# A change to a kernel

A Trainium2 kernel in raw Bass. Each change is traced through the code before it is run; then its result is given, and at the end why.

## The inputs

The reference program's inputs, by name, type and shape:

~~~text
x: float32 [4, 512, 512]
ctx_1024: float32 [4, 512, 256]
L0_xattn_in_proj_w: float32 [512, 256]
L0_xattn_conv_w: float32 [512, 4]
L0_xattn_conv_b: float32 [512]
L0_xattn_x_proj_w: float32 [48, 512]
L0_xattn_dt_proj_w: float32 [512, 16]
L0_xattn_dt_proj_b: float32 [512]
L0_xattn_A_log: float32 [512, 16]
L0_xattn_D: float32 [512]
L0_ffn_lut: float32 [16]
L0_ffn_gate_idx: int32 [1376, 512]
L0_ffn_up_idx: int32 [1376, 512]
L0_ffn_down_idx: int32 [512, 1376]
~~~

## The kernel

This version passes the check below. Parts that the changes do not touch are left out, as marked.

~~~python
from contextlib import ExitStack
import concourse.bass as bass
import concourse.mybir as mybir
ALU = mybir.AluOpType
ACT = mybir.ActivationFunctionType
AX = mybir.AxisListType
F32 = mybir.dt.float32
F16 = mybir.dt.float16
I32 = mybir.dt.int32
I16 = mybir.dt.int16
P = 128
EPS = 1e-5
def after(eng, sem, count):
    if isinstance(count, int) and count <= 0:
        return
    eng.wait_ge(sem, count)
def settled(eng, sem):
    eng.sem_inc(sem, 1)
def mamba_ffn(nc, ctx_t, x, win_t, conv_w, conv_b, xproj_t, dt_t, dt_b, a_log, d_skip, lut, idx, out):
    NB, DM, L = ctx_t.shape
    DI = win_t.shape[1]
    DS = a_log.shape[1]
    DR = dt_t.shape[0]
    KC = conv_w.shape[1]
    NX = xproj_t.shape[1]
    NLUT = lut.shape[0]
    HID = x.shape[2]
    F = idx.shape[1]
    INTER = 1376
    KT = HID // P
    ET = DI // P
    KM = DM // P
    LT = L // P
    JT = -(-INTER // P)
    TC = 256
    CT = TC // P
    NCH = NB * L // TC
    UP0 = KT * INTER
    DN0 = 2 * KT * INTER
    PIECES = 8
    PW = F // (NB * PIECES)
    NPAIR = NLUT // 2
    ACT_AFF = [4, 3, 3, 3, 3, 4, 4, 4]
    POOL_AFF = [NPAIR - n for n in ACT_AFF]
    SLOTS = 4
    AHEAD = 2
    GR = 4
    NG = DS // GR
    assert F == NB * PIECES * PW and F == DN0 + JT * HID and L == CT * P * 2
    assert NX == DR + 2 * DS
    def rows(j):
        return min(P, INTER - j * P)
    def proj_bank(b, et):
        return bank[(0, 1, 6, 7)[et] if isinstance(b, int) and b == 0 else et % 2]
    def pairs(b, s, share):
        return b * sum(share) + s // PIECES * sum(share) + sum(share[:s % PIECES])
    def dram(name, shape):
        return nc.dram_tensor(name, shape, F32, kind="Internal").ap()
    dd_d = dram("dd_scratch", [NCH, P, 2, ET, TC])
    b_d = dram("b_scratch", [NCH, DS, TC])
    ct_d = dram("ct_scratch", [NCH, P, CT, DS])
    ud_d = dram("ud_scratch", [NCH, CT, P, DI])
    gz_d = dram("gz_scratch", [NCH, CT, P, L])
    ctx = ExitStack()
    with ctx:
        def sem(name):
            return ctx.enter_context(nc.semaphore(name))
        def sb(name, shape, dt=F32):
            return ctx.enter_context(nc.sbuf_tensor(name, shape, dt))
        bank = [ctx.enter_context(nc.psum_tensor(f"bank{i}", [P, 512], F32)) for i in range(8)]
# ... lines 71 to 80 left out
        def sa(name, shape, dt=F32):
            return ctxA.enter_context(nc.sbuf_tensor(name, shape, dt))
# ... lines 83 to 115 left out
        def sB(name, shape, dt=F32):
            return ctxB.enter_context(nc.sbuf_tensor(name, shape, dt))
        dd = sB("dd", [P, 2, 2, ET, TC])
        b_rows = sB("b_rows", [P, 2, GR, TC])
        ct = sB("ct", [P, 2, CT, DS])
        init = sB("init", [P, CT, DI])
        dec = sB("dec", [P, SLOTS, ET, TC])
        db = sB("db", [P, SLOTS, ET, TC])
        h = sB("h", [P, SLOTS, ET, TC])
        h_last = sB("h_last", [P, DS, ET])
        acc = sB("acc", [P, CT, DI])
# ... lines 127 to 129 left out
        xn = sB("xn", [P, CT, HID])
        xt_hi = sB("xt_hi", [P, KT, TC], F16)
        xt_lo = sB("xt_lo", [P, KT, TC], F16)
        g_tanh = sB("g_tanh", [P, 2, TC])
        u_gate = sB("u_gate", [P, 2, 2, TC])
        q_gate = sB("q_gate", [P, 2, 2, TC])
        h_hi = sB("h_hi", [P, JT + 1, TC], F16)
        h_lo = sB("h_lo", [P, JT + 1, TC], F16)
        out_sb = sB("out_sb", [P, CT, HID])
        stats2 = sB("stats2", [P, CT, 6])
# ... lines 140 to 150 left out
        S = {name: sem(name) for name in names}
# ... lines 152 to 166 left out
        JG = -(-JT // 2)
        @block.sync
        def _(sp):
            sp.dma_start(lut_in[:], lut.rearrange("(a n) -> a n", a=1).partition_broadcast(P)
                         .rearrange("p a n -> p (a n)")).then_inc(S["lut_loaded"], 16)
            def load_ctx(b):
                sp.dma_start(ctx_sb[:], ctx_t[bass.ds(b, 1)].rearrange("a (k p) l -> p (a k) l", p=P))\
                    .then_inc(S["ctx_loaded"], 16)
            def load_x(b):
                sp.dma_start(x_sb[:], x[bass.ds(b, 1)].rearrange("a (s p) h -> p (a s) h", p=P))\
                    .then_inc(S["xa_loaded"], 16)
            def load_idx(b, s):
                sp.dma_start(idx_sb[:, s % 2, :], idx[:, bass.ds(b * (PIECES * PW) + s * PW, PW)])\
                    .then_inc(idx_loaded[s % 2], 16)
            def half_view(d, b, hf):
                return d[bass.ds(b * 2 + hf, 1)]
            def store_ud(b, tts):
                for tt in tts:
                    sp.wait_ge(S["ud_free"], b * LT + tt + 1)
                    settled(sp, S["passed_sp"])
                    sp.dma_start(half_view(ud_d, b, tt // CT)[:, tt % CT].rearrange("a p e -> p (a e)"),
                                 ud_st[:, tt % 2, :]).then_inc(ud_stored[tt % 2], 16)
            def store_gz(b, sts):
                for st in sts:
                    sp.wait_ge(S["gz_st_ready"], b * LT + st + 1)
                    settled(sp, S["passed_sp"])
                    for hf in range(2):
                        sp.dma_start(
                            half_view(gz_d, b, hf)[:, :, :, st * P:(st + 1) * P].rearrange("a c p s -> p (a c) s"),
                            gz_st[:, st % 2, hf * CT:(hf + 1) * CT, :]).then_inc(gz_stored[st % 2], 16)
            def store_dd(b, et):
                sp.wait_ge(S["sp_ready"], b * ET + et + 1)
                settled(sp, S["passed_sp"])
                dst = dd_d[bass.ds(b * 2, 2)]
                for i, src in enumerate((e_relu, e_ln)):
                    sp.dma_start(dst[:, :, i, et, :].rearrange("c p t -> p c t"),
                                 src[:, et, :].rearrange("p (c t) -> p c t", t=TC)).then_inc(S["dd_stored"], 16)
            load_ctx(0)
            sp.dma_start(win_sb[:], win_t.rearrange("(k p) e -> p k e", p=P)).then_inc(S["win_loaded"], 16)
# ... lines 206 to 214 left out
            def load_dd(c, par):
                sp.dma_start(dd[:, par], dd_d[bass.ds(c, 1)].rearrange("a p k t l -> p (a k) t l"))\
                    .then_inc(dd_loaded[par], 16)
                sp.dma_start(ct[:, par], ct_d[bass.ds(c, 1)].rearrange("a p c n -> p (a c) n"))\
                    .then_inc(dd_loaded[par], 16)
            def load_b(c, g):
                sp.dma_start(b_rows[:, g % 2],
                             b_d[bass.ds(c, 1), g * GR:(g + 1) * GR, :].partition_broadcast(P)
                             .rearrange("p a n t -> p (a n) t")).then_inc(b_loaded[g % 2], 16)
            def load_init(c):
                sp.dma_start(init[:], ud_d[bass.ds(c, 1)].rearrange("a c p e -> p (a c) e"))\
                    .then_inc(S["init_loaded"], 16)
            def load_end(c):
                sp.dma_start(gz[:], gz_d[bass.ds(c, 1)].rearrange("a c p e -> p (a c) e"))\
                    .then_inc(S["gz_loaded"], 16)
                sp.dma_start(x_in[:], x.rearrange("b (v c p) h -> (b v) p c h", p=P, c=CT)[bass.ds(c, 1)]
                             .rearrange("a p c h -> p (a c) h")).then_inc(S["x_loaded"], 16)
            def batch(b, last=False):
                for s in range(PIECES):
                    if not (last and s + 4 >= PIECES):
                        sp.wait_ge(S["cast_ready"], b * PIECES + s + 3)
                        settled(sp, S["passed_sp"])
                        load_idx(b, s + 4)
                    if s == 0 and not last:
                        sp.wait_ge(S["xp_ready"], b * ET + ET)
                        settled(sp, S["passed_sp"])
                        load_ctx(b + 1)
                    if s == 1:
                        sp.wait_ge(S["xdbl_sb_ready"], b + 1)
                        settled(sp, S["passed_sp"])
                        sp.dma_start(b_d[bass.ds(b * 2, 2)].rearrange("c n t -> n c t"),
                                     xdbl_sb[DR:DR + DS, :].rearrange("n (c t) -> n c t", t=TC))\
                            .then_inc(S["b_stored"], 16)
                    if s == 2:
                        if not last:
                            sp.wait_ge(S["zn_ready"], b * LT + LT)
                            settled(sp, S["passed_sp"])
                            load_x(b + 1)
                        sp.wait_ge(S["ct_ready"], b + 1)
                        settled(sp, S["passed_sp"])
                        for hf in range(2):
                            sp.dma_start(half_view(ct_d, b, hf).rearrange("a p c n -> p (a c) n"),
                                         ct_st[:, hf * CT:(hf + 1) * CT, :]).then_inc(S["ct_stored"], 16)
                    if s == 3 and last:
                        sp.wait_ge(S["dd_stored"], b * (ET * 32))
                        for i in range(2):
                            sp.wait_ge(ud_stored[i], b * (LT * 8))
                        sp.wait_ge(S["b_stored"], NB * 16)
                        sp.wait_ge(S["ct_stored"], NB * 32)
                        sp.wait_ge(S["v_ready"], NB * ET)
                        sp.wait_ge(S["zn_ready"], NB * LT)
                        load_dd(0, 0)
                        load_b(0, 0)
                        load_b(0, 1)
                        load_init(0)
                    if s == 4:
                        store_ud(b, (0, 1))
                    if s == 5:
                        store_ud(b, (2, 3))
                        store_dd(b, 0)
                    if s == 6:
                        store_gz(b, (0, 1))
                        store_dd(b, 1)
                    if s == 7:
                        store_gz(b, (2, 3))
                        store_dd(b, 2)
                        store_dd(b, 3)
            batch(0)
            with sp.Fori(1, NB - 1) as b:
                batch(b)
            batch(NB - 1, last=True)
            for i in range(2):
                sp.wait_ge(ud_stored[i], NB * LT * 8)
# ... lines 288 to 293 left out
            def store(f):
                for tt in range(CT):
                    sp.wait_ge(S["out_ready"], CT + f * CT + tt + 1)
                    settled(sp, S["passed_sp"])
                    sp.dma_start(out.rearrange("b (v c p) h -> (b v c) p h", p=P, c=CT)[bass.ds(f * CT + tt, 1)]
                                 .rearrange("a p h -> p (a h)"), out_sb[:, tt, :]).then_inc(out_stored[tt], 16)
            def chunk(c, par, more=True, end=True, fin=True):
                if more:
                    after(sp, S["exp_done"], c * DS * ET)
                    settled(sp, S["passed_sp"])
# ... lines 304 to 308 left out
                for g in range(2, NG):
                    sp.wait_ge(S["db_done"], c * DS + (g - 1) * GR)
                    settled(sp, S["passed_sp"])
                    load_b(c, g)
                    if g == 2 and end:
                        sp.wait_ge(S["x1_ready"], c * 2)
                        settled(sp, S["passed_sp"])
                        load_end(c)
                    if g == 2 and more:
                        sp.wait_ge(S["stt_done"], c * DS * CT + CT)
                        settled(sp, S["passed_sp"])
                        load_init(c + 1)
                if fin:
                    store(c - 2)
                if more:
                    for g in range(2):
                        sp.wait_ge(S["db_done"], c * DS + (g + NG - 1) * GR)
                        settled(sp, S["passed_sp"])
                        load_b(c + 1, g)
# ... lines 328 to 332 left out
            chunk(NCH - 2, 0)
            chunk(NCH - 1, 1, more=False)
            store(NCH - 2)
            store(NCH - 1)
# ... lines 337 to 339 left out
        def _(pool):
# ... lines 341 to 348 left out
            pool.wait_ge(S["setup"], 1)
            def piece(b, s):
                pool.wait_ge(S["bit0_ready"], b * PIECES + s + 1)
                after(pool, S["level"], b * PIECES + s - 1)
                for j in range(ACT_AFF[s % PIECES], NPAIR):
                    settled(pool, S["passed_pool"])
                    pool.tensor_scalar(pair[:, s % 2, j, :], bit0[:, s % 2, :], lut_d[:, j:j + 1],
                                       lut_s[:, 2 * j:2 * j + 1], ALU.mult, ALU.add).then_inc(S["pairs_pool"], 1)
            def low_part(b, s):
                pool.wait_ge(S["whi_ready"], b * PIECES + s + 1)
                cols = bass.ds(b * (PIECES * PW) + s * PW, PW)
                pool.tensor_tensor(w_lo[:, cols], pair[:, s % 2, 0, :], w_hi[:, cols], ALU.subtract)\
                    .then_inc(S["wlo_ready"], 1)
            def z_scales(b):
                pool.wait_ge(S["zstat"], b * 6 + 6)
                after(pool, S["zn_ready"], b * LT)
                pool.tensor_tensor(zsc[:, 2, :], zsc[:, 0, :], half[:], ALU.pow).then_inc(S["zpow"], 1)
                pool.wait_ge(S["zpow"], b * 2 + 1)
                settled(pool, S["passed_pool"])
                pool.tensor_scalar(zsc[:, 3, :], zsc[:, 2, :], 0.5, 1.0, ALU.mult, ALU.mult)\
                    .then_inc(S["zpow"], 1)
            def z_half(b):
                pool.wait_ge(S["zpow"], b * 2 + 2)
                after(pool, S["gzt_ready"], b * LT)
                for st in range(LT):
                    settled(pool, S["passed_pool"])
                    pool.tensor_scalar(zn[:, st, :], x_sb[:, st, :], zsc[:, 1, st:st + 1], zsc[:, 3, st:st + 1],
                                       ALU.add, ALU.mult).then_inc(S["zn_ready"], 1)
            def delta(b, et):
                pool.wait_ge(S["lnt_ready"], b * ET + et + 1)
                pool.tensor_tensor(e_relu[:, et, :], e_ln[:, et, :], e_relu[:, et, :], ALU.add)\
                    .then_inc(S["delta_ready"], 1)
                pool.wait_ge(S["delta_ready"], b * ET + et + 1)
                pool.tensor_tensor(e_ln[:, et, :], e_relu[:, et, :], u_sb[:, et, :], ALU.mult)\
                    .then_inc(S["sp_ready"], 1)
            def batch(b, last=False, late=0):
                for s in range(PIECES):
                    if s or not isinstance(b, int) or b:
                        low_part(b, s - 1)
                    if not (last and s == PIECES - 1):
                        piece(b, s + 1)
                    if s == 0:
                        z_scales(b)
                    if s == 1:
                        z_half(b)
                    if s >= 4 + late:
                        delta(b, s - 4 - late)
                    if s == PIECES - 1 and late:
                        delta(b, ET - 1)
            piece(0, 0)
            batch(0, late=1)
            with pool.Fori(1, NB - 1) as b:
                batch(b)
            batch(NB - 1, last=True)
            low_part(NB - 1, PIECES - 1)
            pool.wait_ge(S["wlo_ready"], NB * PIECES)
            pool.sem_inc(S["phase_a"], 1)
            pool.wait_ge(S["phase_a"], 4)
            def state(c, par, n):
                if n == 0:
                    pool.wait_ge(dd_loaded[par], c * 16 + (32 if par == 0 else 16))
                if n % GR == 0:
                    g = n // GR
                    pool.wait_ge(b_loaded[g % 2], c * (NG // 2 * 16) + 16 * (g // 2 + 1))
                after(pool, S["scan_done"], c * (DS * ET) + (n - SLOTS + 1) * ET)
                pool.tensor_tensor(
                    db[:, n % SLOTS], dd[:, par, 1], b_rows[:, (n // GR) % 2, n % GR:n % GR + 1, :].to_broadcast([P, ET, TC]),
                    ALU.mult).then_inc(S["db_done"], 1)
            def normal(f):
                pool.wait_ge(S["fin_stat"], f * 4 + 4)
                after(pool, S["xn_ready"], f * CT)
                pool.tensor_tensor(nsc[:, 2, :], nsc[:, 0, :], half[:, 0:CT], ALU.pow).then_inc(S["npow"], 1)
                pool.wait_ge(S["npow"], f * 2 + 1)
                settled(pool, S["passed_pool"])
                pool.tensor_scalar(nsc[:, 3, :], nsc[:, 2, :], 256.0, 1.0, ALU.mult, ALU.mult)\
                    .then_inc(S["npow"], 1)
                pool.wait_ge(S["npow"], f * 2 + 2)
                after(pool, S["xnt_ready"], f * 2)
            def normal_rows(f, par):
                for tt in range(CT):
                    settled(pool, S["passed_pool"])
                    pool.tensor_scalar(xn[:, tt, :], x1[:, par, tt, :], nsc[:, 1, tt:tt + 1], nsc[:, 3, tt:tt + 1],
                                       ALU.add, ALU.mult).then_inc(S["xn_ready"], 1)
            def gated(f, g):
                two = 2 if g < JT // 2 else 1
                rp = rows(2 * g)
                slot = g % 2
                pool.wait_ge(S["q_ready"], f * JT + 2 * g + two)
                pool.wait_ge(S["us_ready"], f * JT + 2 * g + two)
                pool.tensor_tensor(u_gate[0:rp, slot, 0:two, :], q_gate[0:rp, slot, 0:two, :],
                                   u_gate[0:rp, slot, 0:two, :], ALU.mult).then_inc(S["hs_ready"], 1)
            def gated_low(f, g):
                two = 2 if g < JT // 2 else 1
                rp = rows(2 * g)
                slot = g % 2
                pool.wait_ge(S["hhi_ready"], f * 6 + g + 1)
                if g == 0:
                    after(pool, S["dn_ready"], f * CT)
                pool.tensor_tensor(h_lo[0:rp, 2 * g:2 * g + two, :], u_gate[0:rp, slot, 0:two, :],
                                   h_hi[0:rp, 2 * g:2 * g + two, :], ALU.subtract).then_inc(S["hlo_ready"], 1)
            def ffn(f, par, m):
                if m == 1:
                    normal(f)
                    normal_rows(f, par)
                if m >= 8 and m % 2 == 0 and m <= DS:
                    gated(f, (m - 8) // 2)
                    if m == DS:
                        gated(f, JG - 1)
                if m >= 9 and m % 2 == 1 and m <= DS + 1:
                    gated_low(f, (m - 9) // 2)
                    if m == DS + 1:
                        gated_low(f, JG - 1)
            def chunk(c, par, ssm=True, more=True, prev=True, rest=True):
                for n in range(DS):
                    if ssm and n + AHEAD < DS:
                        state(c, par, n + AHEAD)
                    if more and n + AHEAD >= DS:
                        state(c + 1, 1 - par, n + AHEAD - DS)
                    if rest:
                        ffn(c - 2, par, DS + n)
                    if prev:
                        ffn(c - 1, 1 - par, n)
            for n in range(AHEAD):
                state(0, 0, n)
            chunk(0, 0, prev=False, rest=False)
            chunk(1, 1, rest=False)
            with pool.Fori(1, NCH // 2 - 1) as p:
                for par in range(2):
                    chunk(p * 2 + par, par)
            chunk(NCH - 2, 0)
            chunk(NCH - 1, 1, more=False)
            chunk(NCH, 0, ssm=False, more=False)
            chunk(NCH + 1, 1, ssm=False, more=False, prev=False)
        @block.scalar
        def _(act):
# ... lines 484 to 492 left out
            act.wait_ge(S["pad_zero"], ET)
            def piece(b, s):
                act.wait_ge(S["bit0_ready"], b * PIECES + s + 1)
                after(act, S["level"], b * PIECES + s - 1)
                for j in reversed(range(ACT_AFF[s % PIECES])):
                    if j == 0:
                        after(act, S["wlo_ready"], b * PIECES + s - 1)
                    act.activation(pair[:, s % 2, j, :], bit0[:, s % 2, :], ACT.Identity, scale=lut_d[:, j:j + 1],
                                   bias=lut_s[:, 2 * j:2 * j + 1]).then_inc(S["pairs_act"], 1)
            def narrow(b, s):
                act.wait_ge(idx_loaded[s % 2], b * (PIECES * 8) + 16 * (s // 2) + 16)
                after(act, S["masks_ready"], b * (3 * PIECES) + 3 * (s - 1))
                act.copy(idx16[:, s % 2, :], idx_sb[:, s % 2, :]).then_inc(S["cast_ready"], 1)
            def high_part(b, s):
                act.wait_ge(S["level"], b * PIECES + s + 1)
                act.copy(w_hi[:, bass.ds(b * (PIECES * PW) + s * PW, PW)], pair[:, s % 2, 0, :])\
                    .then_inc(S["whi_ready"], 1)
            def pad(b, et):
                act.wait_ge(S["xp_ready"], b * ET + et + 1)
                after(act, S["v_ready"], b * ET)
                act.copy(xpad[:, et, KC - 1:], proj_bank(b, et)[:]).then_inc(S["xpad_ready"], 1)
            def gate_u(b, et):
                act.wait_ge(S["v_ready"], b * ET + et + 1)
                after(act, S["lnt_ready"], b * ET)
                after(act, S["gz_ready"], b * LT)
                act.activation(e_exp[:, et, :], bank[2 + et][:], ACT.Identity, scale=0.5,
                               bias=cb_half[:, et:et + 1]).then_inc(S["vhalf_ready"], 1)
                act.activation(v_tanh[:, et, :], bank[2 + et][:], ACT.Tanh, scale=0.5,
                               bias=cb_half[:, et:et + 1]).then_inc(S["vhalf_ready"], 1)
            def z_tanh(b, st):
                act.wait_ge(S["zn_ready"], b * LT + st + 1)
                act.wait_ge(S["u_ready"], b * ET + ET)
                act.activation(v_tanh[:, st, :], zn[:, st, :], ACT.Tanh).then_inc(S["ztanh_ready"], 1)
            def low_rank(b):
                act.wait_ge(S["xdbl_ready"], b + 1)
                after(act, S["b_stored"], b * 16)
                after(act, S["ctt_ready"], b)
                act.copy(xdbl_sb[:], bank[4][0:NX, :]).then_inc(S["xdbl_sb_ready"], 1)
            def soft(b, et):
                act.wait_ge(S["dt_ready"], b * ET + et + 1)
                if et == 0:
                    after(act, S["dd_stored"], b * (ET * 32))
                act.activation(e_exp[:, et, :], bank[et % 2][:], ACT.Abs, bias=vec[:, 1, et:et + 1])\
                    .then_inc(S["eabs_ready"], 1)
                act.activation(e_relu[:, et, :], bank[et % 2][:], ACT.Relu, bias=vec[:, 1, et:et + 1])\
                    .then_inc(S["erelu_ready"], 1)
                act.wait_ge(S["eabs_ready"], b * ET + et + 1)
                act.activation(e_exp[:, et, :], e_exp[:, et, :], ACT.Exp, scale=-1.0)\
                    .then_inc(S["eexp_ready"], 1)
            def log(b, et):
                act.wait_ge(S["t_ready"], b * ET + et + 1)
                act.activation(e_ln[:, et, :], e_ln[:, et, :], ACT.Ln).then_inc(S["ln_ready"], 1)
            def c_rows(b):
                act.wait_ge(S["ctt_ready"], b + 1)
                after(act, S["ct_stored"], b * 32)
                act.copy(ct_st[:], bank[5][:, 0:LT * NX].rearrange("p (t k) -> p t k", k=NX)[:, :, DR + DS:NX])\
                    .then_inc(S["ct_ready"], 1)
            def ud_out(b, tt):
                act.wait_ge(S["ud_ready"], b * LT + tt + 1)
                after(act, ud_stored[tt % 2], b * 32 + 16 * (tt // 2))
                act.copy(ud_st[:, tt % 2, :], bank[6 + tt % 2][:]).then_inc(S["ud_free"], 1)
            def gz_out(b, st):
                act.wait_ge(S["gzt_ready"], b * LT + st + 1)
                after(act, gz_stored[st % 2], b * 64 + 32 * (st // 2))
                act.copy(gz_st[:, st % 2], bank[6 + st % 2][:].rearrange("p (l s) -> p l s", s=P))\
                    .then_inc(S["gz_st_ready"], 1)
            def batch(b, last=False, late=0):
                gates = (0, 1, 1, 2) if late else (None, None, None, 0)
                for s in range(PIECES):
                    if s or not late:
                        high_part(b, s - 1)
                    if not (last and s + 2 >= PIECES):
                        narrow(b, s + 2)
                    if not (last and s == PIECES - 1):
                        piece(b, s + 1)
                    for et in range(ET):
                        if s == gates[et]:
                            gate_u(b, et)
                    if s == 1 + late:
                        low_rank(b)
                    if s in (1 + late, 2 + late):
                        soft(b, 2 * (s - late) - 2)
                        soft(b, 2 * (s - late) - 1)
                    if s == 2 + late:
                        c_rows(b)
                    if s == 3 + late:
                        for et in range(ET):
                            log(b, et)
                    if s == 4:
                        ud_out(b, 0)
                        ud_out(b, 1)
                        z_tanh(b, 0)
                        z_tanh(b, 1)
                    if s == 5:
                        ud_out(b, 2)
                        ud_out(b, 3)
                        if not last:
                            pad(b + 1, 0)
                            pad(b + 1, 1)
                        z_tanh(b, 2)
                        z_tanh(b, 3)
                    if s == 6:
                        if not last:
                            pad(b + 1, 2)
                            pad(b + 1, 3)
                        gz_out(b, 0)
                        gz_out(b, 1)
                    if s == 7:
                        gz_out(b, 2)
                        gz_out(b, 3)
                    if s == 7 and not last:
                        gate_u(b + 1, 0)
                        gate_u(b + 1, 1)
                        gate_u(b + 1, 2)
            narrow(0, 0)
            act.wait_ge(S["setup"], 1)
            act.wait_ge(S["setup_act"], 3)
            piece(0, 0)
            narrow(0, 1)
            for et in range(ET):
                pad(0, et)
            batch(0, late=1)
            with act.Fori(1, NB - 1) as b:
                batch(b)
            batch(NB - 1, last=True)
            high_part(NB - 1, PIECES - 1)
            act.wait_ge(S["whi_ready"], NB * PIECES)
            act.sem_inc(S["phase_a"], 1)
            act.wait_ge(S["phase_a"], 4)
            def decay(c, par, n):
                if n == 0:
                    act.wait_ge(dd_loaded[par], c * 16 + (32 if par == 0 else 16))
                for et in range(ET):
                    if et == 0:
                        after(act, S["scan_done"], c * (DS * ET) + (n - SLOTS + 1) * ET)
                    act.activation(dec[:, n % SLOTS, et, :], dd[:, par, 0, et, :], ACT.Exp,
                                   scale=neg_a[:, et, n:n + 1]).then_inc(S["exp_done"], 1)
            def high_x(f):
                for k in range(2):
                    act.wait_ge(S["xnt_ready"], f * 2 + k + 1)
                    if k == 0:
                        after(act, S["gu_ready"], f * JT)
                    act.copy(xt_hi[:, 2 * k:2 * k + 2, :], bank[4 + k][:].rearrange("p (a t) -> p a t", t=TC))\
                        .then_inc(S["xhi_ready"], 1)
            def gate(f, j):
                r = rows(j)
                act.wait_ge(S["gu_ready"], f * JT + j + 1)
                after(act, S["q_ready"], f * JT + j - 1)
                act.activation(g_tanh[0:r, j % 2, :], bank[4 + j % 2][0:r, 0:TC], ACT.Tanh,
                               scale=tanh_scale[0:r, :])
                if j % 2 == 0:
                    after(act, S["hlo_ready"], f * 6 + max(j // 2 - 1, 0))
                act.activation(u_gate[0:r, (j // 2) % 2, j % 2, :], bank[4 + j % 2][0:r, TC:2 * TC], ACT.Identity,
                               scale=2.0 ** -42).then_inc(S["us_ready"], 1)
            def high_h(f, g):
                two = 2 if g < JT // 2 else 1
                rp = rows(2 * g)
                act.wait_ge(S["hs_ready"], f * 6 + g + 1)
                if g == 0:
                    after(act, S["dn_ready"], f * CT)
                act.copy(h_hi[0:rp, 2 * g:2 * g + two, :], u_gate[0:rp, g % 2, 0:two, :])\
                    .then_inc(S["hhi_ready"], 1)
            def ffn(f, m):
                if m == 3:
                    high_x(f)
                if m > GU0 and m - GU0 - 1 < JT:
                    gate(f, m - GU0 - 1)
                if m >= 8 and m % 2 == 0 and m <= DS:
                    high_h(f, (m - 8) // 2)
                    if m == DS:
                        high_h(f, JG - 1)
            def chunk(c, par, ssm=True, more=True, prev=True, rest=True):
                for n in range(DS):
                    if ssm and n + AHEAD < DS:
                        decay(c, par, n + AHEAD)
                    if more and n + AHEAD >= DS:
                        decay(c + 1, 1 - par, n + AHEAD - DS)
                    if rest:
                        ffn(c - 2, DS + n)
                    if prev:
                        ffn(c - 1, n)
# ... lines 674 to 680 left out
            chunk(NCH - 2, 0)
            chunk(NCH - 1, 1, more=False)
            chunk(NCH, 0, ssm=False, more=False)
            chunk(NCH + 1, 1, ssm=False, more=False, prev=False)
        @block.vector
        def _(dve):
# ... lines 687 to 724 left out
            def lowest_bit(b, s):
                dve.wait_ge(S["cast_ready"], b * PIECES + s + 1)
                after(dve, S["pairs_act"], pairs(b, s - 1, ACT_AFF))
                after(dve, S["pairs_pool"], pairs(b, s - 1, POOL_AFF))
                dve.tensor_scalar(bit0[:, s % 2, :], idx16[:, s % 2, :], 1, None, ALU.bitwise_and)\
                    .then_inc(S["bit0_ready"], 1)
            def mask(b, s, i):
                if i == 2:
                    after(dve, S["level"], b * PIECES + s)
                else:
                    after(dve, S["picked"], b * (2 * PIECES) + (9 + 2 * s + i - 1))
                dve.tensor_scalar(bits[:, i, :], idx16[:, s % 2, :], 2 << i, None, ALU.bitwise_and)\
                    .then_inc(S["masks_ready"], 1)
            def select(b, s, more):
                dve.wait_ge(S["pairs_act"], pairs(b, s + 1, ACT_AFF))
                dve.wait_ge(S["pairs_pool"], pairs(b, s + 1, POOL_AFF))
                for i, inc in ((0, S["picked"]), (1, S["picked"]), (2, S["level"])):
                    k = NPAIR >> (i + 1)
                    dst = pair[:, s % 2].rearrange("p (k two r) w -> p k two r w", two=2, r=1 << i)
                    if i:
                        dve.wait_ge(S["picked"], b * (2 * PIECES) + (9 + 2 * s + i))
                    dve.wait_ge(S["masks_ready"], b * (3 * PIECES) + 3 * s + 1 + i)
                    settled(dve, S["passed_dve"])
                    dve.copy_predicated(dst[:, :, 0, 0, :], bits[:, i:i + 1, :].to_broadcast([P, k, PW]),
                                        dst[:, :, 1, 0, :]).then_inc(inc, 1)
                    if i == 0:
                        mask(b, s, 2)
                    elif more:
                        mask(b, s + 1, i - 1)
            def z_stats(b):
                dve.wait_ge(S["xa_loaded"], b * 16 + 16)
                for st in range(LT):
                    dve.bn_stats(stats[:, st, :], x_sb[:, st, :]).then_inc(S["zstat"], 1)
                dve.wait_ge(S["zstat"], b * 6 + 4)
                settled(dve, S["passed_dve"])
                for st in range(LT):
                    m = dve.bn_aggr(mv[:, st, :], stats[:, st, :])
                m.then_inc(S["zsc_ready"], 1)
                dve.wait_ge(S["zsc_ready"], b + 1)
                after(dve, S["zn_ready"], b * LT)
                dve.tensor_scalar(zsc[:, 0, :], mv[:, :, 1], EPS, None, ALU.add).then_inc(S["zstat"], 1)
                dve.tensor_scalar(zsc[:, 1, :], mv[:, :, 0], -1.0, None, ALU.mult).then_inc(S["zstat"], 1)
            def silu_u(b, et):
                dve.wait_ge(S["vhalf_ready"], b * (2 * ET) + 2 * et + 2)
                if et == 0:
                    after(dve, S["sp_ready"], b * ET)
                    after(dve, S["ud_ready"], b * LT)
                dve.scalar_tensor_tensor(u_sb[:, et, :], v_tanh[:, et, :], 1.0, e_exp[:, et, :],
                                         ALU.add, ALU.mult).then_inc(S["u_ready"], 1)
            def silu_z(b, st):
                dve.wait_ge(S["ztanh_ready"], b * LT + st + 1)
                dve.scalar_tensor_tensor(zn[:, st, :], v_tanh[:, st, :], 1.0, zn[:, st, :],
                                         ALU.add, ALU.mult).then_inc(S["gz_ready"], 1)
            def lost(b, et):
                dve.wait_ge(S["eexp_ready"], b * ET + et + 1)
                if et == 0:
                    after(dve, S["dd_stored"], b * (ET * 32))
                dve.tensor_scalar(e_ln[:, et, :], e_exp[:, et, :], 1.0, None, ALU.add).then_inc(S["w_ready"], 1)
                dve.wait_ge(S["w_ready"], b * ET + et + 1)
                dve.scalar_tensor_tensor(e_exp[:, et, :], e_ln[:, et, :], 1.0, e_exp[:, et, :],
                                         ALU.subtract, ALU.subtract).then_inc(S["t_ready"], 1)
            def less_lost(b, et):
                dve.wait_ge(S["ln_ready"], b * ET + et + 1)
                dve.tensor_tensor(e_ln[:, et, :], e_ln[:, et, :], e_exp[:, et, :], ALU.subtract)\
                    .then_inc(S["lnt_ready"], 1)
            def batch(b, last=False, late=0):
                for s in range(PIECES):
                    more = not (last and s == PIECES - 1)
                    if more:
                        lowest_bit(b, s + 1)
                    if s == 0 and not late:
                        silu_u(b, 0)
                        silu_u(b, 1)
                    if s == 3 + late:
                        lost(b, 2)
                        lost(b, 3)
                    if s == 4 + late:
                        less_lost(b, 0)
                        less_lost(b, 1)
                    select(b, s, more)
                    if s == 1 and late:
                        silu_u(b, 0)
                        silu_u(b, 1)
                    if s == (1 if late else 0):
                        silu_u(b, 2)
                        if not late:
                            silu_u(b, 3)
                    if s == 2 and late:
                        silu_u(b, 3)
                    if s == 2 + late:
                        lost(b, 0)
                        lost(b, 1)
                    if s == 4 + late:
                        less_lost(b, 2)
                        less_lost(b, 3)
                    if s in (5, 6):
                        silu_z(b, 2 * s - 10)
                        silu_z(b, 2 * s - 9)
                    if s == 7 and not last:
                        z_stats(b + 1)
            z_stats(0)
            batch(0, late=1)
            with dve.Fori(1, NB - 1) as b:
                batch(b)
            batch(NB - 1, last=True)
            dve.wait_ge(S["level"], NB * PIECES)
            dve.wait_ge(S["setup"], 1 + ET * (KC + 1))
            dve.sem_inc(S["phase_a"], 1)
            dve.wait_ge(S["phase_a"], 4)
            for tt in range(CT):
                dve.sem_inc(S["out_ready"], 1)
                dve.sem_inc(out_stored[tt], 16)
            def scans(c, par, n):
                dve.wait_ge(S["db_done"], c * DS + n + 1)
                after(dve, S["ht_ready"], c * (DS * CT) + (n - SLOTS + 1) * CT)
                if par == 0:
                    after(dve, S["hl_saved"], c * (DS // 2) + max(n - SLOTS + 1, 0))
                elif n < 2:
                    dve.wait_ge(S["hl_saved"], c * (DS // 2) + (DS // 2 - 1) + n)
                dve.wait_ge(S["exp_done"], c * (DS * ET) + (n + 1) * ET)
                for et in range(ET):
                    first = 0.0 if par == 0 else h_last[:, n, et:et + 1]
                    dve.tensor_tensor_scan(h[:, n % SLOTS, et, :], dec[:, n % SLOTS, et, :], db[:, n % SLOTS, et, :],
                                           first, ALU.mult, ALU.add).then_inc(S["scan_done"], 1)
            def outputs(c, par, n):
                for tt in range(CT):
                    dve.wait_ge(S["ht_ready"], c * (DS * CT) + n * CT + tt + 1)
                    if n == 0:
                        if tt == 0:
                            dve.wait_ge(S["init_loaded"], c * 16 + 16)
                            after(dve, S["x1_ready"], c * 2)
                        base = init
                    else:
                        dve.wait_ge(S["stt_done"], c * (DS * CT) + (n - 1) * CT + tt + 1)
                        base = acc
                    dve.scalar_tensor_tensor(acc[:, tt, :], bank[2 * (n % 2) + tt][:], ct[:, par, tt, n:n + 1],
                                             base[:, tt, :], ALU.mult, ALU.add).then_inc(S["stt_done"], 1)
            def save(c, n):
                dve.wait_ge(S["scan_done"], c * (DS * ET) + (n + 1) * ET)
                dve.tensor_copy(h_last[:, n, :], h[:, n % SLOTS, :, TC - 1]).then_inc(S["hl_saved"], 1)
            def finish(c, par):
                dve.wait_ge(S["stt_done"], (c + 1) * (DS * CT))
                dve.wait_ge(S["gz_loaded"], c * 16 + 16)
                dve.tensor_tensor(x1[:, par], acc[:], gz[:], ALU.mult).then_inc(S["x1_ready"], 1)
                dve.wait_ge(S["x_loaded"], c * 16 + 16)
                dve.wait_ge(S["x1_ready"], c * 2 + 1)
                dve.tensor_tensor(x1[:, par], x1[:, par], x_in[:], ALU.add).then_inc(S["x1_ready"], 1)
                dve.wait_ge(S["x1_ready"], c * 2 + 2)
                for tt in range(CT):
                    m = dve.bn_stats(stats2[:, tt, :], x1[:, par, tt, :])
                m.then_inc(S["fin_stat"], 1)
                dve.wait_ge(S["fin_stat"], c * 4 + 1)
                settled(dve, S["passed_dve"])
                for tt in range(CT):
                    m = dve.bn_aggr(mv2[:, tt, :], stats2[:, tt, :])
                m.then_inc(S["fin_stat"], 1)
                dve.wait_ge(S["fin_stat"], c * 4 + 2)
                after(dve, S["xn_ready"], c * CT)
                dve.tensor_scalar(nsc[:, 0, :], mv2[:, :, 1], EPS, None, ALU.add).then_inc(S["fin_stat"], 1)
                dve.tensor_scalar(nsc[:, 1, :], mv2[:, :, 0], -1.0, None, ALU.mult).then_inc(S["fin_stat"], 1)
            def low_x(f):
                for k in range(2):
                    dve.wait_ge(S["xhi_ready"], f * 2 + k + 1)
                    if k == 0:
                        after(dve, S["gu_ready"], f * JT)
                    dve.tensor_tensor(xt_lo[:, 2 * k:2 * k + 2, :], bank[4 + k][:].rearrange("p (a t) -> p a t", t=TC),
                                      xt_hi[:, 2 * k:2 * k + 2, :], ALU.subtract).then_inc(S["xlo_ready"], 1)
            def gate(f, j):
                r = rows(j)
                dve.wait_ge(S["us_ready"], f * JT + j + 1)
                if j % 2 == 0:
                    after(dve, S["hs_ready"], f * 6 + max(j // 2 - 1, 0))
                dve.scalar_tensor_tensor(q_gate[0:r, (j // 2) % 2, j % 2, :], g_tanh[0:r, j % 2, :], 1.0,
                                         bank[4 + j % 2][0:r, 0:TC], ALU.add, ALU.mult).then_inc(S["q_ready"], 1)
            def result(f, par, tt):
                dve.wait_ge(S["dn_ready"], f * CT + tt + 1)
                dve.wait_ge(out_stored[tt], 16 + f * 16)
                dve.scalar_tensor_tensor(out_sb[:, tt, :], bank[6 + tt][:], out_scale, x1[:, par, tt, :],
                                         ALU.mult, ALU.add).then_inc(S["out_ready"], 1)
# ... lines 904 to 916 left out
            def chunk(c, par, ssm=True, prev=True, rest=True):
                for n in range(DS):
                    if ssm:
                        scans(c, par, n)
                        if n >= 2:
                            outputs(c, par, n - 2)
                        if n and par == 0:
                            save(c, n - 1)
                    if prev:
                        ffn(c - 1, 1 - par, n)
                    if rest:
                        ffn(c - 2, par, DS + n)
# ... lines 929 to 936 left out
        def _(pe):
            def in_proj(b, et):
                if not isinstance(b, int) or b:
                    after(pe, S["xpad_ready"], b * ET + max(et - 1, 0))
                if et < 2:
                    after(pe, S["eexp_ready"], b * ET)
                    after(pe, S["erelu_ready"], b * ET)
                for k in range(KM):
                    m = pe.matmul(proj_bank(b, et)[:], win_sb[:, k, et * P:(et + 1) * P], ctx_sb[:, k, :],
                                  start=(k == 0), stop=(k == KM - 1))
                m.then_inc(S["xp_ready"], 1)
            def conv(b, et):
                pe.wait_ge(S["xpad_ready"], b * ET + et + 1)
                after(pe, S["vhalf_ready"], b * (2 * ET))
                if et == 2:
                    after(pe, S["xdbl_sb_ready"], b)
                if et == 3:
                    after(pe, S["ct_ready"], b)
                for k in range(KC):
                    m = pe.matmul(bank[2 + et][:], conv_diag[:, et, k, :], xpad[:, et, k:k + L],
                                  start=(k == 0), stop=(k == KC - 1))
                m.then_inc(S["v_ready"], 1)
            def low_rank(b):
# ... lines 960 to 966 left out
                for et in range(ET):
                    if et >= 2:
                        pe.wait_ge(S["eexp_ready"], b * ET + et - 1)
                        pe.wait_ge(S["erelu_ready"], b * ET + et - 1)
                    else:
                        pe.wait_ge(S["xpad_ready"], b * ET + ET)
                    pe.matmul(bank[et % 2][:], dt_sb[:, et * P:(et + 1) * P], xdbl_sb[0:DR, :],
# ... lines 974 to 980 left out
            def skip_part(b, tt):
                if tt < 2:
                    after(pe, S["gz_st_ready"], b * LT)
                else:
                    pe.wait_ge(S["ud_free"], b * LT + tt - 1)
                for et in range(ET):
                    m = pe.matmul(bank[6 + tt % 2][:, et * P:(et + 1) * P], u_sb[:, et, tt * P:(tt + 1) * P],
                                  d_diag[:, et, :], start=True, stop=True)
                m.then_inc(S["ud_ready"], 1)
            def gate_part(b, st):
                pe.wait_ge(S["gz_ready"], b * LT + st + 1)
                if st < 2:
                    pe.wait_ge(S["ud_free"], b * LT + st + 3)
                else:
                    pe.wait_ge(S["gz_st_ready"], b * LT + st - 1)
                for lt in range(LT):
                    m = pe.transpose(bank[6 + st % 2][:, lt * P:(lt + 1) * P], zn[:, st, lt * P:(lt + 1) * P],
                                     ident[:])
                m.then_inc(S["gzt_ready"], 1)
            def batch(b, last=False):
                low_rank(b)
                for tt in range(LT):
                    skip_part(b, tt)
                if not last:
                    pe.wait_ge(S["ctx_loaded"], b * 16 + 32)
                    in_proj(b + 1, 0)
                    in_proj(b + 1, 1)
                    in_proj(b + 1, 2)
                    in_proj(b + 1, 3)
                gate_part(b, 0)
                gate_part(b, 1)
                if not last:
                    conv(b + 1, 0)
                    conv(b + 1, 1)
                gate_part(b, 2)
                gate_part(b, 3)
                if not last:
                    conv(b + 1, 2)
                    conv(b + 1, 3)
# ... lines 1020 to 1029 left out
            with pe.Fori(1, NB - 1) as b:
                batch(b)
            batch(NB - 1, last=True)
            pe.wait_ge(S["ud_free"], NB * LT)
            pe.wait_ge(S["gz_st_ready"], NB * LT)
# ... lines 1035 to 1039 left out
            def turn(c, n):
                for tt in range(CT):
                    after(pe, S["stt_done"], c * (DS * CT) + (n - 2) * CT + tt + 1)
                    for et in range(ET):
                        if tt == 0:
                            pe.wait_ge(S["scan_done"], c * (DS * ET) + n * ET + et + 1)
                        m = pe.transpose(bank[2 * (n % 2) + tt][:, et * P:(et + 1) * P],
                                         h[:, n % SLOTS, et, tt * P:(tt + 1) * P], ident[:])
                    m.then_inc(S["ht_ready"], 1)
            def turn_x(f):
                for k in range(2):
                    after(pe, S["q_ready"], f * JT)
                    after(pe, S["us_ready"], f * JT)
                    pe.wait_ge(S["xn_ready"], f * CT + CT)
                    for a in range(2):
                        for tt in range(CT):
                            kt = 2 * k + a
                            m = pe.transpose(bank[4 + k][:, a * TC + tt * P:a * TC + (tt + 1) * P],
                                             xn[:, tt, kt * P:(kt + 1) * P], ident[:])
                    m.then_inc(S["xnt_ready"], 1)
            def gate_up(f, j):
                r = rows(j)
                if j == 0:
                    pe.wait_ge(S["xlo_ready"], f * 2 + 2)
                else:
                    after(pe, S["q_ready"], f * JT + j - 1)
                    after(pe, S["us_ready"], f * JT + j - 1)
                for part, w0 in ((0, 0), (TC, UP0)):
                    i = 0
                    for kt in range(KT):
                        cols = slice(w0 + kt * INTER + j * P, w0 + kt * INTER + j * P + r)
                        for w, v in ((w_hi, xt_hi), (w_hi, xt_lo), (w_lo, xt_hi)):
                            m = pe.matmul(bank[4 + j % 2][0:r, part:part + TC], w[:, cols], v[:, kt, :],
                                          start=(i == 0), stop=(i == 3 * KT - 1))
                            i += 1
# ... lines 1075 to 1089 left out
            def chunk(c, ssm=True, prev=True, rest=True):
                for n in range(DS):
                    if rest and n < len(down_parts):
                        down(c - 2, n)
                    if prev and n >= GU0:
                        gate_up(c - 1, n - GU0)
                    if prev and n == 3:
                        turn_x(c - 1)
                    if ssm:
                        turn(c, n)
# ... lines 1100 to 1106 left out
def kernel(x, ctx_1024, L0_xattn_in_proj_w, L0_xattn_conv_w, L0_xattn_conv_b, L0_xattn_x_proj_w,
# ... lines 1108 to 1113 left out
    def tiles(a):
        a = np.asarray(a)
        n = -(-a.shape[0] // part)
        full = np.zeros((n * part, a.shape[1]), a.dtype)
        full[:a.shape[0]] = a
        return full.reshape(n, part, a.shape[1]).transpose(1, 0, 2).reshape(part, -1)
    def lay(a):
        return np.ascontiguousarray(np.asarray(a))
# ... lines 1122 to 1137 left out
    args = [nc.dram_tensor(f"in_{k}", a.shape, mybir.dt.from_np(a.dtype), kind="ExternalInput").ap()
            for k, a in arrays.items()]
    out = nc.dram_tensor("out_0", arrays["x"].shape, F32, kind="ExternalOutput").ap()
# ... lines 1141 to 1144 left out
~~~

## The check

Each version is built for the chip and then run in the instruction-level simulator with its race detector on. The run must end, and the outputs must be finite and agree with the reference within bounds. A version can fail by a data race, a semaphore race, a deadlock, NaN or inf, wrong values, a read of memory that it has not written, or a refusal by the build. The simulator fills memory that was never written with NaN and refuses most reads of bytes that still belong to an earlier tile. The race detector takes semaphore waits and drains, with what follows from them, as order. Queue order serves between TensorE's matmuls and transposes, except in the row-tile case below; on another engine it does not order a compute instruction's write after an earlier compute instruction's read, whatever the distance. It also counts as data races, when nothing orders them, two engines on one PSUM bank and 32-partition quadrant, reads included; two matmuls from different row tiles of one tiling mode into one bank and quadrant; and two Pool instructions in which different Q7 cores both read or both write the same 16 partitions, the cores being counted from each operand's start partition. A wait on an engine's compute instruction covers its earlier compute instructions. Most reads of SBUF or PSUM bytes last written under another tensor's name are refused, padding included.

## Change 1, to the kernel above

~~~diff
--- before.py
+++ after.py
@@ -561,10 +561,10 @@
                 for s in range(PIECES):
                     if s or not late:
                         high_part(b, s - 1)
+                    if not (last and s == PIECES - 1):
+                        piece(b, s + 1)
                     if not (last and s + 2 >= PIECES):
                         narrow(b, s + 2)
-                    if not (last and s == PIECES - 1):
-                        piece(b, s + 1)
                     for et in range(ET):
                         if s == gates[et]:
                             gate_u(b, et)
@@ -794,35 +794,26 @@
                         lowest_bit(b, s + 1)
                     if s == 0 and not late:
                         silu_u(b, 0)
-                        silu_u(b, 1)
-                    if s == 3 + late:
-                        lost(b, 2)
-                        lost(b, 3)
+                    select(b, s, more)
+                    if s == 0 and not late:
+                        for et in range(1, ET):
+                            silu_u(b, et)
+                    if s == 1 and late:
+                        for et in range(ET - 1):
+                            silu_u(b, et)
+                    if s == 2 and late:
+                        silu_u(b, ET - 1)
+                    if s in (2 + late, 3 + late):
+                        lost(b, 2 * (s - late) - 4)
+                        lost(b, 2 * (s - late) - 3)
                     if s == 4 + late:
-                        less_lost(b, 0)
-                        less_lost(b, 1)
-                    select(b, s, more)
-                    if s == 1 and late:
-                        silu_u(b, 0)
-                        silu_u(b, 1)
-                    if s == (1 if late else 0):
-                        silu_u(b, 2)
-                        if not late:
-                            silu_u(b, 3)
-                    if s == 2 and late:
-                        silu_u(b, 3)
-                    if s == 2 + late:
-                        lost(b, 0)
-                        lost(b, 1)
-                    if s == 4 + late:
-                        less_lost(b, 2)
-                        less_lost(b, 3)
+                        for et in range(ET):
+                            less_lost(b, et)
                     if s in (5, 6):
                         silu_z(b, 2 * s - 10)
                         silu_z(b, 2 * s - 9)
                     if s == 7 and not last:
                         z_stats(b + 1)
-            z_stats(0)
             batch(0, late=1)
             with dve.Fori(1, NB - 1) as b:
                 batch(b)
~~~

### Trace

1. The diff, in order.
 - ACT `batch`: `piece(b, s + 1)` moves ahead of `narrow(b, s + 2)`. Touches `pair`, `idx16`, `pairs_act`, `cast_ready`.
 - DVE `batch`, `silu_u`: for `late=0`, index 1 moves behind `select`; otherwise the same calls are regrouped. Touches `u_sb`, `u_ready`.
 - DVE `batch`, `lost(2)` and `lost(3)` move from before `select` to after it at s = 3+late. Touches `e_ln`, `e_exp`, `w_ready`, `t_ready`.
 - DVE `batch`, `less_lost(0)` and `less_lost(1)` move behind `select` at s = 4+late. Touches `e_ln`, `lnt_ready`.
 - DVE, before `batch(0, late=1)`: `z_stats(0)` is removed. Touches `stats`, `mv`, `zsc`, `zstat`, `zsc_ready`.

2. ACT order. Does `piece(s+1)` need something that `narrow(s+2)` gives? It waits for `bit0_ready` at b*8+s+2, which comes from `lowest_bit(s+1)`. That waits for `cast_ready` at s+2, the increment of `narrow(s+1)`.
 - s = 0: `narrow(0,1)` is issued before `batch`.
 - s = 3: `narrow(0,4)` was issued at s = 2.
 - s = 6 of a middle batch: `narrow(b,7)` was issued at s = 5. At s = 7, `piece(b,8)` needs `narrow(b,8)`, also from the trip before.
 - `piece(s+1)` also waits for `level` at s, which `select(s-1)` gives.
 - `narrow(s+2)` waits for masks up to 3*(s+1), through `mask(b,s,2)`; from ACT `select(s)` needs only its pairs of piece s, issued earlier.
 The move makes no cycle, and the overwrite of `idx16` keeps its own wait.

3. `silu_u`. With `late=0` the calls run 0, select, 1, 2, 3 at s = 0; with `late=1` they are 0, 1, 2 at s = 1 and 3 at s = 2, as before. Can `select(b,0)` now sit in front of something it depends on? `select(b,0)` needs the pairs of piece (b,0). ACT issues them at s = 7 of the previous batch, ahead of `gate_u(b,0..2)`; Pool issues them there too. Neither needs `u_ready`. Each `silu_u` keeps its `vhalf_ready` wait, and the reuse waits are on et == 0, still first on the queue. No fault.

4. `lost` and `less_lost`. Does `select(3+late)` depend on `lost(2)`? It needs the pairs of piece 3+late, which ACT and Pool issue at their trip 2+late. ACT `log` comes at s = 3+late, behind `piece(4+late)`. That piece needs `lowest_bit(4+late)`, which DVE issues at the top of trip 3+late, and `level` 3+late, from the `select` one trip earlier. So `log` blocks until `lost(2)` and `lost(3)` have run, and these follow `select` without a cycle.
 For `less_lost`: `select(4+late)` needs piece 4+late, already ahead of `log` on ACT. Pool's first `delta` is at trip 4+late, behind `piece(5+late)`, while the select needs Pool only through piece 4+late. The waits on `eexp_ready`, `w_ready` and `ln_ready` travel with the helpers. This closes too.

5. The removed `z_stats(0)`. Is it called anywhere else? In `batch` the one call is `z_stats(b + 1)` under `if s == 7 and not last`. From `batch(0)` that is `z_stats(1)`. The omitted DVE lines 687 to 724 stand before `def z_stats`, so they cannot call that later definition in straight-line code. The printed increments of `zstat` are all inside `z_stats`: four from `bn_stats`, two from `tensor_scalar`. The threshold `b * 6 + 6` matches exactly six per batch starting with batch 0, and the inner `b * 6 + 4` agrees, so a hidden extra six does not fit the passing count.

6. Pool by hand. `piece(0, 0)` issues NPAIR − 4 pairs. `batch(0, late=1)`, s = 0: `low_part` is skipped since b is the integer 0; `piece(0,1)` runs; then `z_scales(0)` executes `pool.wait_ge(S["zstat"], b * 6 + 6)`, a wait for 6. The value is 0. Who could raise it? Only DVE in `z_stats(1)`, at s = 7 of `batch(0)`.

7. Can DVE reach s = 7 with Pool held there?
 - ACT, s = 0: `piece(1)`, then `narrow(2)` and `gate_u(0,0)`. At s = 1, `piece(2)` reaches j = 0 and executes `after(act, S["wlo_ready"], 1)`. That increment is Pool's `low_part(0,0)`, at Pool trip 1, behind the stuck wait. ACT stops, before `gate_u(0,1)`.
 - DVE, s = 1: `select(0,1)` has its pairs, since pieces 0 and 1 are complete. Then `silu_u(0,0)` passes with `vhalf_ready` 2, and `silu_u(0,1)` waits for 4, which only the unissued `gate_u(0,1)` gives. DVE stops.
 - Even without that, `select(0,2)` needs Pool's piece 2, never issued.
 - A second closing of the cycle: `z_stats(1)` waits for `xa_loaded` 32. SP issues `load_x(1)` only after `zn_ready` 4, which Pool's `z_half(0)` gives after the stuck `z_scales(0)`.
 So `zstat` cannot reach 6.

8. Could an earlier failure appear? `zsc` is read by Pool only after the `zstat` wait, so the unwritten bytes are never read. The instructions that do run before the halt keep their waits, by steps 2 to 4. Nothing printed points to a race or unwritten read first.

9. Weighing. The reorderings close. The dropped `z_stats(0)` takes away the only producer for Pool's wait for `zstat` 6 in batch 0, and Pool, then ACT, then DVE and SP stand still on every schedule. The forecast is a deadlock early in the first batch.

Verdict before the run: it deadlocks (chance of passing: 2 in 100).

### Result

The version deadlocked.

~~~text
DeadlockException: Deadlock detected!
simulate(): machine quiescent with 9 timeline(s) still parked — deadlock:
  Core 0: DVE waits for ACT, ACT waits for PL, PL waits for DVE.
  The program has branches, so an instruction said to be still to come may never run.
  Core 0: DVE is stuck at I-3860 (TensorScalarPtr, kernel.py:772): vhalf_ready (Sem115) is 2 and must be >= 4. ACT I-2035 (Activation, kernel.py:518) would add 1, but comes 3 instructions after I-2030, where ACT is stuck; 21 more instructions would add to it.
  Core 0: ACT is stuck at I-2030 (Activation, kernel.py:500): wlo_ready (Sem149) is 0 and must be >= 1. PL I-830 (TensorTensor, kernel.py:360) would add 1, but comes 3 instructions after I-825, where PL is stuck; 23 more instructions would add to it.
  Core 0: PL is stuck at I-825 (TensorTensor, kernel.py:365): zstat (Sem133) is 0 and must be >= 6. DVE I-4036 (BNStats, kernel.py:757) would add 1, but comes 91 instructions after I-3860, where DVE is stuck; 11 more instructions would add to it.
  Core 0: PE is stuck at I-6316 (EventSemaphore, just before kernel.py:954): vhalf_ready (Sem115) is 2 and must be >= 6. ACT I-2035 (Activation, kernel.py:518) would add 1, but comes 3 instructions after I-2030, where ACT is stuck; 21 more instructions would add to it.
  Core 0: SP is stuck at I-72 (EventSemaphore, just before kernel.py:
~~~

## Trying a fix

Steps 5 to 7 of the trace found this fault. PL stands in `z_scales(0)` with `zstat` 0 of 6, ACT at `wlo_ready` 0 of 1, and DVE at `vhalf_ready` 2 of 4, because the change removed `z_stats(0)`. The repair puts that call back ahead of `batch(0, late=1)`.

~~~diff
--- before.py
+++ after.py
@@ -815,4 +815,5 @@
                     if s == 7 and not last:
                         z_stats(b + 1)
+            z_stats(0)
             batch(0, late=1)
             with dve.Fori(1, NB - 1) as b:
~~~

The restored call gives four `bn_stats` increments and two `tensor_scalar` increments, the 6 that Pool waits for, and its inner thresholds 4 and 1 fit batch 0. It needs only `xa_loaded` 16, as before the change. The regrouped `piece`, `silu_u`, `lost` and `less_lost` calls now run in full for the first time. Their waits travel with them and no cycle shows, but an overwrite formerly ordered through queue position could still surface as a race. Chance of passing: 83 in 100.

The patched version passed the check.

The pass confirms that the restored `z_stats(0)` cures the deadlock, and that the moved `piece`, `silu_u`, `lost` and `less_lost` calls run through in the patched version, which was not run on a chip. Of the change it takes back only the deleted call. It adds no other wait, and no second place in the printed code needs mending. The load that gives `xa_loaded` 16 for batch 0 is not in the printed lines, so the attempt took it from the left-out ones; the pass bears that out. No run tested the moved calls one by one.

## Why change 1 failed

The deciding rule comes from the code: a wait needs a producer that is not queued behind it. Before the change, `z_stats(0)` stood ahead of `batch(0, late=1)`, so batch 0's statistics depended on no later trip of the loop. A chip would hang as well; the Trainium skill's page on debugging hangs lists unsatisfiable semaphore waits as a cause. The failing version was not run on a chip.

The trace in hindsight. Steps 5 to 7 decided it, and their chain of waits holds: the message shows the three stops that they name. Only step 6's answer to who could raise `zstat` is too narrow, in naming `z_stats(1)` alone. The message counts twelve instructions that would add to `zstat`, so the six in the loop's `z_stats(b + 1)` belong too, behind the same halt.

Step 5 inferred from the printed counts that the left-out DVE lines add nothing to `zstat`; the reported value of 0 settles that for the moment of the halt. Step 7's second closing, through `xa_loaded` 32 and `zn_ready` 4, agrees with the code but is not named in the printed part of the message. Steps 2 to 4, on the moved calls, agree with the pass of the patched version, which keeps them.

To carry over. When a loop issues work for `b + 1`, check that any edit near it still leaves batch 0 a producer that is not queued behind work waiting for its result: compare the first consumer's threshold, here `zstat` 6, with the increments that can run before it.
